# A change to a kernel

A Trainium2 kernel in raw Bass. Each change is traced through the code before it is run; then its result is given, and at the end why.

## The inputs

From the reference program:

~~~python
kernel_name = 'mk_cond_seq_d2_seqx_r8_99d3f7'
~~~

The reference program's inputs, by name, type and shape:

~~~text
x: float32 [8, 256, 128]
itok_B_34_63: int32 [8]
fside_Bx16xSxS_0: float32 [8, 16, 256, 256]
itok_B_0_15: int32 [8]
mask_Bx1xSxS_bk0: bool [8, 1, 256, 256]
L0_cond_W_ada: float32 [128, 256]
L0_cond_b_ada: float32 [256]
L0_cond_Wq: float32 [128, 128]
L0_cond_bq: float32 [128]
L0_cond_Wk: float32 [128, 128]
L0_cond_bk: float32 [128]
L0_cond_Wv: float32 [128, 128]
L0_cond_bv: float32 [128]
L0_cond_Wo: float32 [128, 128]
L0_cond_bo: float32 [128]
L0_cond_W1: float32 [128, 512]
L0_cond_b1: float32 [512]
L0_cond_W2: float32 [512, 128]
L0_cond_b2: float32 [128]
L0_cond_g2: float32 [128]
L0_cond_beta2: float32 [128]
L1_cond_down_W: float32 [32, 128]
L1_cond_down_b: float32 [32]
L1_cond_up_W: float32 [128, 32]
L1_cond_up_b: float32 [128]
L1_cond_expert_W: float32 [16, 32, 32]
L1_cond_expert_b: float32 [16, 32]
L1_cond_domain_emb: float32 [16, 32]
L1_cond_ln_gamma: float32 [128]
L1_cond_ln_beta: float32 [128]
~~~

## The kernel

This version passes the check below. Parts that the changes do not touch are left out, as marked.

~~~python
import concourse.bass as bass
from concourse import mybir
from contextlib import ExitStack
def cond_seq_kernel(nc, x, tstep, fside, domain, mask, wts, cols, rows, down, up, expert,
                    identf, identb, out):
    fp32 = mybir.dt.float32
    bf16 = mybir.dt.bfloat16
    i32 = mybir.dt.int32
    u8 = mybir.dt.uint8
    ALU = mybir.AluOpType
    ACT = mybir.ActivationFunctionType
    B, S, D = x.shape
    H = fside.shape[1]
    HD = D // H
    P = 128
    QT = S // P
    FF = 4
    A = down.shape[1]
    NE = 16
    G = 4
    NG = H // G
    QS = float(HD) ** -0.5
    EPS = 1e-5
    MASKED = -3.0e38
    RING = 8
# ... lines 26 to 39 stand in the diff
    with ctx:
        def sb(name, shape, dt=fp32):
            return ctx.enter_context(nc.sbuf_tensor(name, shape, dt))
        def sem(name):
            return ctx.enter_context(nc.semaphore(name))
        wts_sb = sb("wts_sb", [P, wts.shape[1]])
        WQ, WK, WV, WO = (wts_sb[:, i * D:(i + 1) * D] for i in range(4))
# ... lines 47 to 49 left out
        cols_sb = sb("cols_sb", [P, cols.shape[1]])
# ... lines 51 to 54 left out
        rows_sb = sb("rows_sb", [P, 3, D])
        down_sb = sb("down_sb", [P, A])
        up_sb = sb("up_sb", [A + 1, D])
        idf = sb("idf", [P, P])
# ... lines 59 to 66 stand in the diff
        qkf = sb("qkf", [P, 2, S])
        parts = sb("parts", [P, 2, NPARTS, S], bf16)
        qk_rest = sb("qk_rest", [P, 2, S])
# ... lines 70 to 74 left out
        F = sb("F", [P, RING, G, QT, S])
        mx = sb("mx", [P, 2, QT, H])
        nanfix = sb("nanfix", [P, 2, QT, H])
        PT = sb("PT", [P, NPT, QT, S])
        ctxA = sb("ctxA", [P, NG, S])
        csum = sb("csum", [P, QT, H])
        ctxn = sb("ctxn", [P, QT, D])
        ctxT = sb("ctxT", [P, S])
# ... lines 83 to 89 stand in the diff
        th = sb("th", [P, FF, S])
        x3T = sb("x3T", [P, B, S])
        hid = sb("hid", [A, B, S])
        ghid = hid
        expert_sb = PT[0:A + 1, :, :, :].rearrange("p n t s -> p (n t s)")[:, 0:expert.shape[1]]
        eoT = PT[0:A + 1, 0:4, :, :].rearrange("p n t s -> p (n t) s")
        emb = sb("emb", [P, 8, B])
        emb_i = sb("emb_i", [P, B], i32)
        dom_i = sb("dom_i", [A + 1, B], i32)
        dom = sb("dom", [A + 1, 6, B])
        ada = sb("ada", [P, 2, B])
        qbias = sb("qbias", [P, 1])
        wsel = sb("wsel", [A, B, A])
# ... lines 103 to 109 stand in the diff
        SB = banks[0:2]
        ZB = banks[2:4]
        CB = banks[4]
        MA, MB, MC = banks[5:8]
        GROUPS = [(i, i + 1) for i in range(0, B - 2, 2)] + [(B - 2,), (B - 1,)]
        SHARED = 2
        EB = ZB[0]
# ... lines 117 to 119 left out
        def turned_ctx_banks(c):
            return SB if c == B - 1 else (MB, MC)
# ... lines 122 to 134 stand in the diff
        x_in = [sem(f"x_in{i}") for i in range(B)]
        mask_in = [sem(f"mask_in{i}") for i in range(2)]
        f_in = [sem(f"f_in{i}") for i in range(RING)]
# ... lines 138 to 141 left out
        STEPS = range(-1, B + 1)
        def item(n, back):
            return n - back if 0 <= n - back < B else None
        def turning(n, h):
            s = H * n + h - LAG
            return (s // H, s % H) if 0 <= s < B * H else None
# ... lines 148 to 180 stand in the diff
                sp.dma_start(x_sb[:, b, :, :], x[b].rearrange("(t p) d -> p t d", p=P)).then_inc(x_in[b], 16)
            def load_mask(b):
                if b >= 2:
                    sp.wait_ge(sm["maskb_ready"], b - 1)
                sp.dma_start(mask_sb[:, b % 2, :, :],
                             mask[b, 0].rearrange("(t p) k -> p t k", p=P)).then_inc(mask_in[b % 2], 16)
            def load_bias(b, g):
                r = (b * NG + g) % RING
                if b >= 2:
                    sp.wait_ge(sm["turned"], H * (b - 2) + G * (g + 1))
                sp.dma_start(F[:, r, :, :, :],
                             fside[b, G * g:G * (g + 1)].rearrange("h (t p) k -> p h t k", p=P)
                             ).then_inc(f_in[r], 16)
            sp.dma_start(emb_i[:, :], tstep.rearrange("(o b) -> o b", o=1).to_broadcast([P, B])
# ... lines 195 to 201 left out
            sp.dma_start(dom_i[:, :], domain.rearrange("(o b) -> o b", o=1).to_broadcast([A + 1, B])
# ... lines 203 to 207 left out
            sp.dma_start(rows_sb[:, :, :], rows.rearrange("(o r) d -> o r d", o=1).to_broadcast([P, 3, D])
                         ).then_inc(sm["rows_in"], 16)
            sp.dma_start(expert_sb, expert).then_inc(sm["expert_in"], 16)
            for b in range(B):
# ... lines 212 to 222 left out
                if b >= 2:
                    sp.wait_ge(sm["scores_done"], H * (b - 1))
                sp.wait_ge(parts_out[1], 16 * NPARTS * (b + 1))
                for h0, h1, done in ((0, G, sm["first_in"]), (G, H, k_in[0])) if b == 0 else ((0, H, k_in[b % 2]),):
                    sp.dma_start(kstack[0:KROWS, b % 2, h0:h1, :].rearrange("p h s -> p (h s)"),
                                 kparts_dram[b % 2].rearrange("j i d h s -> (j i d) (h s)")[:, h0 * S:h1 * S]
                                 ).then_inc(done, 16)
# ... lines 230 to 236 left out
                for g in range(2 if b == 0 else 1, NG):
# ... lines 238 to 242 left out
            for q in (2, 3, 0, 1, 4):
                b0, nb = GROUPS[q][0], len(GROUPS[q])
                if q < SHARED:
                    sp.wait_ge(sm["y_ready"], q + 1)
                else:
                    sp.wait_ge(sm["last_ready"], QT * (b0 + nb - 2 * SHARED))
                sp.dma_start(out[b0:b0 + nb].rearrange("b (t p) d -> p (b t) d", p=P),
                             y[:, b0:b0 + nb, :, :].rearrange("p b t d -> p (b t) d")
                             ).then_inc(sm["out_done"], 16)
# ... lines 252 to 257 stand in the diff
            def nan_fix(n):
                if n >= 2:
                    pool.wait_ge(sm["rsum_fixed"], n - 1)
                pool.wait_ge(sm["scores_read"], H * (n + 1))
                pool.tensor_scalar(nanfix[:, n % 2, :, :], mx[:, n % 2, :, :], 2.0, 0.0,
                                   ALU.mult, ALU.mult).then_inc(sm["nan_ready"], 1)
            def qk_rest_out(b):
                pool.wait_ge(sm["qk_ready"], 4 * (b + 1))
                if b >= 1:
                    pool.wait_ge(sm["part2_ready"], b + 1)
                pool.tensor_tensor(out=qk_rest[:, :, :], in0=qkf[:, :, :], in1=parts[:, :, 0, :],
                                   op=ALU.subtract).then_inc(sm["rest_ready"], 1)
            def qk_part3(b, w):
# ... lines 271 to 276 stand in the diff
                pool.memset(eoT[A:A + 1, :, :], 1.0).then_inc(sm["pads_set"], 1)
                pool.wait_ge(sm["pads_set"], 1)
            def gamma_beta(j):
                yt = y[:, 2 * j:2 * j + 2, :, :].rearrange("p b t d -> p (b t) d")
                pool.wait_ge(sm["y_norm"], 2 * QT * (j + 1))
                pool.tensor_tensor(out=yt, in0=yt, in1=rows_sb[:, 1:2, :].to_broadcast([P, 2 * QT, D]),
                                   op=ALU.mult).then_inc(sm["y_step"], 1)
                pool.wait_ge(sm["y_step"], j + 1)
                pool.tensor_tensor(out=yt, in0=yt, in1=rows_sb[:, 2:3, :].to_broadcast([P, 2 * QT, D]),
# ... lines 286 to 302 stand in the diff
            nc.scalar.activation(emb[:, 3, :], emb[:, 2, :], ACT.Sin).then_inc(sm["emb_sin"], 1)
            act.wait_ge(sm["emb_sin"], 1)
            nc.scalar.activation(emb[:, 4, :], emb[:, 3, :], ACT.Exp, scale=-1.0).then_inc(sm["emb_exp"], 1)
            act.wait_ge(sm["cols_in"], 16)
            nc.scalar.activation(qbias[:, :], col(BQ), ACT.Copy, scale=QS)
            def x1T_out(b):
                act.wait_ge(sm["t1_done"], b + 1)
                act.wait_ge(sm["ada_ready"], 2)
                if b >= 2:
                    act.wait_ge(sm["vp_done"], b - 1)
                nc.scalar.activation(x1T[:, b % 2, :], MA[:, 0:S], ACT.Identity, bias=ada[:, 1, b:b + 1],
                                     scale=ada[:, 0, b:b + 1]).then_inc(sm["x1T_ready"], 1)
            def residual_out(b):
                act.wait_ge(sm["x1T_ready"], b + 1)
                if b >= 3:
                    act.wait_ge(sm["o_done"], b - 2)
                nc.scalar.activation(x1bT[:, b % 3, :], x1T[:, b % 2, :], ACT.Identity, bias=col(BO)
                                     ).then_inc(sm["x1bT_ready"], 1)
            def mask_bias(b):
                act.wait_ge(mask_in[b % 2], 16 * (b // 2 + 1))
                if b >= 2:
                    act.wait_ge(sm["scores_done"], H * (b - 1))
                nc.scalar.activation(maskb[:, b % 2, :, :], mask_sb[:, b % 2, :, :], ACT.Copy,
                                     scale=MASKED).then_inc(sm["maskb_ready"], 1)
            def qk_out(b):
                if b >= 1:
                    act.wait_ge(sm["qkp_done"], 2 * b + 2)
# ... lines 330 to 332 left out
                for w, src, bias, scale in ((1, MA[:, S:2 * S], col(BK), 1.0),
                                            (0, q_bank(b)[:, 0:S], qbias[:, :], QS)):
                    if b == 0:
                        act.wait_ge(sm["qkp_done"], 2 - w)
                    for dst in (qkf[:, w, :], parts[:, w, 0, :]):
                        nc.scalar.activation(dst, src, ACT.Identity, bias=bias, scale=scale
                                             ).then_inc(sm["qk_ready"], 1)
            def first_q_stack(b):
# ... lines 341 to 344 left out
                for h0, h1, done in ((0, G, sm["first_in"]), (G, H, q_in[0])):
                    for j in range(NPARTS):
                        act.dma_start(qstack[j * NPARTS * HD:(j + 1) * NPARTS * HD, 0, h0:h1, :]
                                      .rearrange("p h s -> p (h s)"),
                                      qparts_dram[0].rearrange("i d h s -> (i d) (h s)")[:, h0 * S:h1 * S]
                                      ).then_inc(done, 16)
            def probs(c, h):
                k = H * c + h
                act.wait_ge(sm["turned"], k + 1)
                if k == 0:
                    act.wait_ge(sm["wsel_mm"], 1)
# ... lines 356 to 362 stand in the diff
                    act.wait_ge(sm["tc_done"], 2 * c)
                nc.scalar.activation(ctxA[:, 2 * j:2 * j + 2, :],
                                     CB[:, :].rearrange("p (g q) -> p g q", g=2), ACT.Copy
                                     ).then_inc(sm["ctxA_ready"], 1)
            def ctxT_out(c):
                act.wait_ge(sm["tc2_done"], c + 1)
                if c >= 1:
                    act.wait_ge(sm["o_done"], c)
                nc.scalar.activation(ctxT[:, :], MB[:, 0:S], ACT.Copy).then_inc(sm["ctxT_ready"], 1)
            def x2_out(c):
                act.wait_ge(sm["o_done"], c + 1)
                if c >= 2:
                    act.wait_ge(sm["ff2_done"], c - 1)
                nc.scalar.activation(x2[:, c % 2, :, :], MC[:, 0:S].rearrange("p (t d) -> p t d", t=QT),
                                     ACT.Copy).then_inc(sm["x2_ready"], 1)
            def hT_out(c):
# ... lines 379 to 381 left out
                nc.scalar.activation(hT[:, :], MB[:, S:2 * S], ACT.Identity, bias=col(BETA2), scale=col(G2)
                                     ).then_inc(sm["hT_ready"], 1)
            def th_out(c, j):
# ... lines 385 to 387 left out
                nc.scalar.activation(th[:, 2 * j:2 * j + 2, :], u[:, 2 * j:2 * j + 2, :], ACT.Tanh,
                                     scale=0.851).then_inc(sm["th_ready"], 1)
            def x3_out(c):
                act.wait_ge(sm["ff2_done"], c + 1)
                nc.scalar.activation(x3T[:, c, :], MA[:, 0:S], ACT.Identity, bias=col(B2)
                                     ).then_inc(sm["x3_ready"], 1)
            def hid_out(c):
                act.wait_ge(sm["dn_done"], c + 1)
                nc.scalar.activation(hid[:, c, :], MA[0:A, S:2 * S], ACT.Identity, bias=col(DOWNB, 1, A)
                                     ).then_inc(sm["hid_ready"], 1)
            def gelu(j):
                for b in GROUPS[j]:
                    act.wait_ge(sm["hid_ready"], b + 1)
                    nc.scalar.activation(ghid[:, b, :], hid[:, b, :], ACT.Gelu).then_inc(sm["ghid_ready"], 1)
            def eo_out(j):
                act.wait_ge(sm["eo_done"], j + 1)
                act.wait_ge(sm["ctx_done"], NG * B)
                for b in GROUPS[j]:
                    nc.scalar.activation(eoT[0:A, b, :], EB[0:A, (b % 2) * S:(b % 2 + 1) * S], ACT.Identity,
                                         bias=bsel[:, b:b + 1]).then_inc(sm["eo_ready"], 1)
            def norm3_out(j):
                act.wait_ge(sm["nmr_ready"], 1)
# ... lines 410 to 416 stand in the diff
                     5: [(residual_out, -1)], 9: [(mask_bias, -1)], 10: [(x3_out, 2), (ctxT_out, 1)],
                     12: [(x2_out, 1)], 13: [(hid_out, 2)]}
            y2, z = B - 2, B - 1
            drain = {(-1, 10): [(first_q_stack, 0)],
                     (B, 3): [(hT_out, y2)],
                     (B, 5): [(gelu, 0), (th_out, y2, 0), (ctxT_out, z), (th_out, y2, 1), (eo_out, 0),
                              (x2_out, z), (gelu, 1), (eo_out, 1), (gelu, 2), (x3_out, y2), (hT_out, z), (eo_out, 2),
                              (hid_out, y2), (gelu, 3), (th_out, z, 0), (eo_out, 3), (th_out, z, 1),
# ... lines 425 to 430 stand in the diff
                    w = using(n, h)
                    if w is not None and w[1] % 2 == 1:
                        ctxA_out(w[0], w[1] // 2)
                    for f, back in table.get(h, []) if n < B else []:
                        c = item(n, back)
                        if c is not None:
# ... lines 437 to 440 left out
        def _(dve):
            def stats1(t0, t1):
                for t in range(t0, t1):
                    if t % QT == 0:
                        dve.wait_ge(x_in[t // QT], 16)
                    nc.vector.bn_stats(st1[:, t, :], x_sb[:, t // QT, t % QT, :]).then_inc(sm["stats1"], 1)
                for t in range(t0, t1):
                    dve.wait_ge(sm["stats1"], t0 + t + 1)
                    nc.vector.bn_aggr(mv1[:, t, :], st1[:, t, :]).then_inc(sm["stats1"], 1)
# ... lines 450 to 453 left out
            nc.vector.tensor_scalar(emb[:, 1, :], emb[:, 0, :], RESCALE / STEPS_T, None, ALU.mult
                                    ).then_inc(sm["emb_x"], 1)
            dve.wait_ge(sm["emb_x"], 2)
            nc.vector.tensor_scalar(emb[:, 0, :], emb[:, 1, :], col(FREQ), None, ALU.mult
# ... lines 458 to 464 left out
            link(nc.vector.tensor_scalar(emb[:, 1, :], emb[:, 0, :], 1.0 / 6.283185307179586, col(PHASE),
                                         ALU.mult, ALU.add))
            link(nc.vector.tensor_scalar(emb[:, 2, :], emb[:, 1, :], ROUND, ROUND, ALU.add, ALU.subtract))
            for tau in (TAU1, TAU2, TAU3):
                link(nc.vector.scalar_tensor_tensor(emb[:, 0, :], emb[:, 2, :], -tau, emb[:, 0, :],
                                                    ALU.mult, ALU.add))
            nc.vector.tensor_scalar(emb[:, 1, :], col(PHASE).to_broadcast([P, B]), 6.283185307179586, None,
                                    ALU.mult).then_inc(sm["emb_x"], 1)
            dve.wait_ge(sm["emb_x"], 4)
            nc.vector.tensor_tensor(out=emb[:, 5, :], in0=emb[:, 0, :], in1=emb[:, 1, :], op=ALU.add
                                    ).then_inc(sm["emb_x"], 1)
            dve.wait_ge(sm["emb_x"], 5)
            nc.vector.tensor_scalar(emb[:, 2, :], emb[:, 5, :], 3.1415925, -3.1415925, ALU.min, ALU.max
                                    ).then_inc(sm["emb_x"], 1)
# ... lines 479 to 500 stand in the diff
                                    ).then_inc(sm["ada_ready"], 1)
            nc.vector.tensor_scalar(ada[:, 1, :], MC[:, B:2 * B], col(BADA_H), None, ALU.add
# ... lines 503 to 511 left out
            dlink(nc.vector.tensor_scalar(dom[:, 1, :], dom[:, 0, :], 0.0, float(NE - 1), ALU.max, ALU.min))
            dlink(nc.vector.tensor_tensor(out=dom[:, 2, :], in0=dom[:, 0, :], in1=dom[:, 1, :],
                                          op=ALU.is_equal))
            dlink(nc.vector.tensor_scalar(dom[:, 3, :], dom[:, 1, :], col(ECOL, 1, E1), None, ALU.is_equal))
# ... lines 516 to 522 stand in the diff
                nc.vector.tensor_tensor(out=qk_rest[:, w, :], in0=qkf[:, w, :], in1=parts[:, w, 0, :],
                                        op=ALU.subtract).then_inc(sm["rest_ready"], 1)
                dve.wait_ge(sm["rest_ready"], k + 1)
                nc.vector.tensor_copy(parts[:, w, 1, :], qk_rest[:, w, :]).then_inc(sm["part2_ready"], 1)
                dve.wait_ge(sm["part2_ready"], k + 1)
# ... lines 528 to 536 stand in the diff
                                  ).then_inc(sm["wsel_ready"], 1)
            nc.vector.tensor_copy(bsel[:, :], MC[0:A, A * B:A * B + B]).then_inc(sm["wsel_ready"], 1)
            def scores(n, h):
                r = (n * NG + h // G) % RING
                dve.wait_ge(sm["scores_done"], H * n + h + 1)
                if h % G == 0:
                    dve.wait_ge(f_in[r], 16 * ((n * NG + h // G) // RING + 1))
                if h == 0 and n >= 2:
                    dve.wait_ge(sm["nan_ready"], n - 1)
                for t in range(QT):
                    last = nc.vector.tensor_tensor_reduce(
                        out=F[:, r, h % G, t, :], in0=SB[h % 2][:, t * S:(t + 1) * S], in1=F[:, r, h % G, t, :],
                        scale=1.0, scalar=-3.4e38, op0=ALU.add, op1=ALU.max,
                        accum_out=mx[:, n % 2, t, h:h + 1])
                last.then_inc(sm["scores_read"], 1)
            def center(n, h):
                r = (n * NG + h // G) % RING
                dve.wait_ge(sm["scores_read"], H * n + h + 1)
# ... lines 555 to 561 stand in the diff
                dve.wait_ge(sm["ones_set"], 2)
                if b >= 2:
                    dve.wait_ge(sm["ctx_done"], NG * (b - 1))
                for t in range(QT):
                    last = nc.vector.tensor_tensor(
                        out=vaug[:, b % 2, t, :, 0:HD],
                        in0=MA[:, t * D:(t + 1) * D].rearrange("p (h d) -> p h d", h=H),
                        in1=rows_sb[:, 0, :].rearrange("p (h d) -> p h d", h=H), op=ALU.add)
                last.then_inc(sm["v_ready"], 1)
            def norm_ctx(c):
                dve.wait_ge(sm["tc_done"], 2 * (c + 1))
                dve.wait_ge(sm["nan_ready"], c + 1)
                if c >= 1:
                    dve.wait_ge(sm["tc2_done"], c)
                tb = [bank[:, :].rearrange("p (h e) -> p h e", h=H) for bank in turned_ctx_banks(c)]
                for t in range(QT):
                    last = nc.vector.tensor_tensor(out=csum[:, t, :], in0=tb[t][:, :, HD],
                                                   in1=nanfix[:, c % 2, t, :], op=ALU.add)
                last.then_inc(sm["rsum_fixed"], 1)
# ... lines 581 to 583 left out
                for t in range(QT):
                    last = nc.vector.tensor_tensor(
                        out=ctxn[:, t, :].rearrange("p (h d) -> p h d", h=H), in0=tb[t][:, :, 0:HD],
                        in1=csum[:, t, :].unsqueeze(2).to_broadcast([P, H, HD]), op=ALU.mult)
                last.then_inc(sm["ctxn_ready"], 1)
            def stats2(c):
                dve.wait_ge(sm["x2_ready"], c + 1)
                if c >= 1:
                    dve.wait_ge(sm["z2_ready"], c)
                for t in range(QT):
                    nc.vector.bn_stats(st2[:, t, :], x2[:, c % 2, t, :]).then_inc(sm["stats2"], 1)
# ... lines 595 to 613 stand in the diff
                if c >= 1:
                    dve.wait_ge(sm["ff2_done"], c)
                nc.vector.tensor_tensor(out=u[:, 2 * j:2 * j + 2, :],
                                        in0=(MB, MC)[j][:, :].rearrange("p (f s) -> p f s", f=2),
                                        in1=col(B1 + 2 * j, 2).unsqueeze(2).to_broadcast([P, 2, S]),
                                        op=ALU.add).then_inc(sm["u_ready"], 1)
            def halve_w2(n):
                dve.wait_ge(sm["w2_in"], 16)
                nc.vector.tensor_scalar(W2, W2, 0.5, None, ALU.mult).then_inc(sm["w2_halved"], 1)
            def g_out(c, j):
                dve.wait_ge(sm["th_ready"], 2 * c + j + 1)
                uu = u[:, 2 * j:2 * j + 2, :]
                nc.vector.scalar_tensor_tensor(uu, th[:, 2 * j:2 * j + 2, :], 1.0, uu, ALU.add, ALU.mult
# ... lines 627 to 630 left out
            def group_tiles(q):
                k0 = QT * GROUPS[q][0]
                return range(k0, k0 + QT * len(GROUPS[q]))
            def up_tile(q, i):
                return UB[q][:, (i % (2 * QT)) * D:(i % (2 * QT) + 1) * D]
            def norm3_stats(q):
                dve.wait_ge(sm["up_done"], q + 1)
                tiles = group_tiles(q)
                for i in tiles:
                    nc.vector.bn_stats(st3[:, i, :], up_tile(q, i)).then_inc(sm["st3_step"], 1)
# ... lines 641 to 693 stand in the diff
                        if c is not None and not (f is qk_part2 and c == 0):
                            f(c)
# ... lines 696 to 698 left out
        def _(pe):
            mm = nc.tensor.matmul
            def turn(dst, src, start=True, stop=True):
                return mm(dst, src, idf[:, :], start=start, stop=stop, is_transpose=True)
            def turn_z1(b):
                pe.wait_ge(sm["z1_ready"], b + 1)
                if b == 0:
                    pe.wait_ge(sm["idf_in"], 16)
                if b >= 2:
                    pe.wait_ge(sm["v_ready"], b - 1)
                if b >= 4:
                    pe.wait_ge(sm["hid_ready"], b - 3)
                for t in range(QT):
                    last = turn(MA[:, t * P:(t + 1) * P], z1[:, b % 2, t, :])
                last.then_inc(sm["t1_done"], 1)
            def project_qk(b):
                pe.wait_ge(sm["x1T_ready"], b + 1)
                mm(MA[:, S:2 * S], WK, x1T[:, b % 2, :], start=True, stop=True).then_inc(sm["qkp_done"], 1)
                mm(q_bank(b)[:, 0:S], WQ, x1T[:, b % 2, :], start=True, stop=True).then_inc(sm["qkp_done"], 1)
            def project_v(b):
                pe.wait_ge(sm["qk_ready"], 4 * min(b + 2, B))
                for t in range(QT):
                    last = mm(MA[:, t * D:(t + 1) * D], x1T[:, b % 2, t * P:(t + 1) * P], WV, start=True, stop=True)
                last.then_inc(sm["vp_done"], 1)
            def score(n, h):
                bank = SB[h % 2]
                if h == 0:
                    pe.wait_ge(sm["maskb_ready"], n + 1)
# ... lines 727 to 729 left out
                if h == (G if n == 0 else 0):
                    pe.wait_ge(q_in[n % 2], 16 * NPARTS * (n // 2 + 1))
                    pe.wait_ge(k_in[n % 2], 16 * (n // 2 + 1))
                if H * n + h >= 2:
                    pe.wait_ge(sm["scores_read"], H * n + h - 1)
                mm(bank[:, :], idb[:, :], maskb[:, n % 2, :, :].rearrange("p t s -> p (t s)"),
                   start=True, stop=False)
                for t in range(QT):
                    last = mm(bank[:, t * S:(t + 1) * S], qstack[0:KROWS, n % 2, h, t * P:(t + 1) * P],
                              kstack[0:KROWS, n % 2, h, :], start=False, stop=(t == QT - 1))
                last.then_inc(sm["scores_done"], 1)
# ... lines 741 to 747 stand in the diff
                for kt in range(QT):
                    for t in range(QT):
                        last = turn(bank[:, kt * S + t * P:kt * S + (t + 1) * P],
                                    F[:, r, h % G, t, kt * P:(kt + 1) * P])
                last.then_inc(sm["turned"], 1)
            def context(c, g):
                pe.wait_ge(sm["probs_ready"], H * c + G * (g + 1))
                if g == 0:
                    pe.wait_ge(sm["v_ready"], c + 1)
                if g % 2 == 0 and NG * c + g >= 2:
                    pe.wait_ge(sm["ctxA_ready"], (NG * c + g) // 2)
                for kt in range(QT):
                    for j in range(G):
                        h = G * g + j
                        last = mm(CB[32 * j:32 * j + 32, (g % 2) * S:(g % 2 + 1) * S],
                                  vaug[:, c % 2, kt, h, :], PT[:, (H * c + h) % NPT, kt, :],
                                  start=(kt == 0), stop=(kt == QT - 1))
                last.then_inc(sm["ctx_done"], 1)
            def turn_ctx(c):
# ... lines 767 to 769 left out
                else:
                    if c < B - 1:
                        pe.wait_ge(sm["u_ready"], 2 * c)
                    else:
                        pe.wait_ge(sm["scores_read"], H * B)
                for t in range(QT):
                    for g in range(NG):
                        last = turn(turned_ctx_banks(c)[t][:, g * P:(g + 1) * P], ctxA[:, g, t * P:(t + 1) * P])
                    last.then_inc(sm["tc_done"], 1)
            def turn_ctxn(c):
                pe.wait_ge(sm["ctxn_ready"], c + 1)
                if c == B - 1:
                    pe.wait_ge(sm["u_ready"], 2 * c - 1)
                for t in range(QT):
                    last = turn(MB[:, t * P:(t + 1) * P], ctxn[:, t, :])
                last.then_inc(sm["tc2_done"], 1)
            def out_project(c):
                pe.wait_ge(sm["ctxT_ready"], c + 1)
                pe.wait_ge(sm["x1bT_ready"], c + 1)
                if c == B - 1:
                    pe.wait_ge(sm["u_ready"], 2 * c)
                for t in range(QT):
                    o = MC[:, t * D:(t + 1) * D]
                    mm(o, ctxT[:, t * P:(t + 1) * P], WO, start=True, stop=False)
                    last = turn(o, x1bT[:, c % 3, t * P:(t + 1) * P], start=False, stop=True)
                last.then_inc(sm["o_done"], 1)
            def turn_z2(c):
                pe.wait_ge(sm["z2_ready"], c + 1)
                for t in range(QT):
                    last = turn(MB[:, S + t * P:S + (t + 1) * P], z2[:, t, :])
                last.then_inc(sm["t2_done"], 1)
            def ff1(c, j):
                if j == 0:
                    pe.wait_ge(sm["hT_ready"], c + 1)
                else:
                    pe.wait_ge(sm["x2_ready"], c + 1)
                for i in range(2):
                    f = 2 * j + i
                    last = mm((MB, MC)[j][:, i * S:(i + 1) * S], W1[:, f * P:(f + 1) * P], hT[:, :],
                              start=True, stop=True)
                last.then_inc(sm["ff1_done"], 1)
            def ff2(c):
# ... lines 812 to 814 left out
                pe.wait_ge(sm["v_ready"], min(c + 3, B))
                for f in range(FF):
                    mm(MA[:, 0:S], W2[:, f * P:(f + 1) * P], u[:, f, :], start=(f == 0), stop=False)
                for t in range(QT):
                    last = turn(MA[:, t * P:(t + 1) * P], x2[:, c % 2, t, :], start=False, stop=(t == QT - 1))
                last.then_inc(sm["ff2_done"], 1)
# ... lines 821 to 840 left out
            def expert(j):
                if j == 0:
                    pe.wait_ge(sm["probs_ready"], H * B)
                else:
                    pe.wait_ge(sm["eo_ready"], GROUPS[j][0])
                for b in GROUPS[j]:
                    pe.wait_ge(sm["ghid_ready"], b + 1)
                    last = mm(EB[0:A, (b % 2) * S:(b % 2 + 1) * S], wsel[:, b, :], ghid[:, b, :],
                              start=True, stop=True)
                last.then_inc(sm["eo_done"], 1)
            def up_project(j):
                if j == 0:
                    pe.wait_ge(sm["up_in"], 16)
                    pe.wait_ge(sm["pads_set"], 1)
                    pe.wait_ge(sm["probs_ready"], H * B)
                if j == 1:
                    pe.wait_ge(sm["ctxn_ready"], B)
# ... lines 858 to 861 left out
                for b in GROUPS[j]:
                    pe.wait_ge(sm["eo_ready"], b + 1)
                    for t in range(QT):
                        o = UB[j][:, (b % 2 * QT + t) * D:(b % 2 * QT + t + 1) * D]
                        mm(o, eoT[:, b, t * P:(t + 1) * P], up_sb[:, :], start=True, stop=False)
                        last = turn(o, x3T[:, b, t * P:(t + 1) * P], start=False, stop=True)
                last.then_inc(sm["up_done"], 1)
            table = {0: [(turn_z1, -1)], 2: [(turn_z2, 2), (project_qk, -1)], 4: [(lambda c: ff1(c, 0), 2)],
                     5: [(lambda c: ff1(c, 1), 2), (project_v, 0)], 8: [(turn_ctx, 1)],
                     10: [(ff2, 2), (turn_ctxn, 1)], 12: [(out_project, 1)], 13: [(down_project, 2)]}
            y2, z = B - 2, B - 1
            drain = {(B, 3): [(turn_z2, y2)],
                     (B, 5): [(ff1, y2, 0), (turn_ctx, z), (ff1, y2, 1), (turn_ctxn, z), (expert, 0),
                              (out_project, z), (up_project, 0), (expert, 1), (ff2, y2), (up_project, 1),
                              (turn_z2, z), (expert, 2), (down_project, y2), (ff1, z, 0), (ff1, z, 1),
                              (expert, 3), (up_project, 2), (up_project, 3), (ff2, z), (down_project, z),
                              (expert, 4), (up_project, 4)]}
            for n in STEPS:
                for h in range(H):
                    c = item(n, 0)
                    if c is not None:
                        score(c, h)
                    t = turning(n, h)
                    if t is not None:
                        turn_scores(*t)
                    w = using(n, h)
                    if w is not None:
                        context(*w)
                    for f, back in table.get(h, []) if n < B else []:
                        c = item(n, back)
                        if c is not None and not (f in (turn_z1, project_qk) and c == 0):
# ... lines 893 to 895 left out
def kernel(**inputs):
# ... lines 897 to 904 left out
    B, S, D = a["x"].shape
    H = a["fside_Bx16xSxS_0"].shape[1]
    A = a["L1_cond_down_W"].shape[0]
    NE = a["L1_cond_expert_W"].shape[0]
    P, half = 128, D // 2
# ... lines 910 to 917 left out
    by_dim = lambda v: v.reshape(*v.shape[:-1], H, D // H).swapaxes(-1, -2).reshape(v.shape)
# ... lines 919 to 938 left out
    for name, v in arrays.items():
        v = np.ascontiguousarray(v)
        named[f"in_{name}"] = v
        args.append(nc.dram_tensor(f"in_{name}", v.shape, mybir.dt.from_np(v.dtype), kind="ExternalInput").ap())
# ... lines 943 to 946 left out
~~~

## The check

Each version is built for the chip and then run in the instruction-level simulator with its race detector on. The run must end, and the outputs must be finite and agree with the reference within bounds. A version can fail by a data race, a semaphore race, a deadlock, NaN or inf, wrong values, a read of memory that it has not written, or a refusal by the build. The simulator fills memory that was never written with NaN and refuses most reads of bytes that still belong to an earlier tile. The race detector takes semaphore waits and drains, with what follows from them, as order. Queue order serves between TensorE's matmuls and transposes, except in the row-tile case below; on another engine it does not order a compute instruction's write after an earlier compute instruction's read, whatever the distance. It also counts as data races, when nothing orders them, two engines on one PSUM bank and 32-partition quadrant, reads included; two matmuls from different row tiles of one tiling mode into one bank and quadrant; and two Pool instructions in which different Q7 cores both read or both write the same 16 partitions, the cores being counted from each operand's start partition. A wait on an engine's compute instruction covers its earlier compute instructions. Most reads of SBUF or PSUM bytes last written under another tensor's name are refused, padding included.

## Change 1, to the kernel above

~~~diff
--- before.py
+++ after.py
@@ -26,14 +26,13 @@
     NPT = 8
     NPARTS = 3
     KROWS = NPARTS * NPARTS * HD
+    EARLY = 3 * QT
     LAG = 4
     TAU1 = 6.28125
     TAU2 = 0.0019350051879882812
     TAU3 = 6.283185307179586 - TAU1 - TAU2
     RESCALE, STEPS_T = 4000.0, 100.0
     ROUND = 12582912.0
-    ROUNDS = 3
-    MAGIC = float(0x5F3759DF)
     qparts_dram = nc.dram_tensor("qparts_dram", [2, NPARTS, HD, H, S], bf16).ap()
     kparts_dram = nc.dram_tensor("kparts_dram", [2, NPARTS, NPARTS, HD, H, S], bf16).ap()
     ctx = ExitStack()
@@ -59,8 +58,9 @@
         idb = sb("idb", [P, P], bf16)
         x_sb = sb("x_sb", [P, B, QT, D])
         st1 = sb("st1", [P, B * QT, 6])
+        exponent = sb("exponent", [P, 1])
         mv1 = sb("mv1", [P, B * QT, 2])
-        nt1 = sb("nt1", [P, 4, B * QT])
+        rstd1 = sb("rstd1", [P, B * QT])
         z1 = sb("z1", [P, 2, QT, D])
         x1T = sb("x1T", [P, 2, S])
         x1bT = sb("x1bT", [P, 3, S])
@@ -83,7 +83,7 @@
         x2 = sb("x2", [P, 2, QT, D])
         st2 = sb("st2", [P, QT, 6])
         mv2 = sb("mv2", [P, 2, QT, 2])
-        nt2 = sb("nt2", [P, 4, QT])
+        rstd2 = sb("rstd2", [P, QT])
         z2 = sb("z2", [P, QT, D])
         hT = sb("hT", [P, S])
         u = sb("u", [P, FF, S])
@@ -103,7 +103,7 @@
         bsel = sb("bsel", [A, B])
         st3 = sb("st3", [P, B * QT, 6])
         mv3 = sb("mv3", [P, B * QT, 2])
-        nt3 = sb("nt3", [P, 4, B * QT])
+        rstd3 = sb("rstd3", [P, B * QT])
         nmr3 = sb("nmr3", [P, B * QT])
         y = x_sb
         banks = [ctx.enter_context(nc.psum_tensor(f"bank{i}", [P, 512], fp32)) for i in range(8)]
@@ -122,13 +122,13 @@
         names = """w_in w2_in w2_halved cols_in rows_in down_in up_in expert_in idf_in idb_in
             t_in dom_in ones_set pads_set first_in
             emb_x emb_sin emb_exp emb_silu ada_mm ada_ready dom_ready wsel_mm wsel_ready
-            stats1 y1_seed nt1_step z1_ready t1_done x1T_ready x1bT_ready qkp_done qk_ready
+            exponent_set eps_added stats1 rstd1_ready z1_ready t1_done x1T_ready x1bT_ready qkp_done qk_ready
             rest_ready part2_ready parts_ready
-            vp_done v_ready maskb_ready scores_done scores_read centered
+            vp_done v_ready maskb_ready scores_done scores_read vec_centered pool_centered act_centered
             nan_ready turned probs_ready ctx_done ctxA_ready tc_done rsum_fixed rsum_inv
-            ctxn_ready tc2_done ctxT_ready o_done x2_ready stats2 y2_seed nt2_step z2_ready
+            ctxn_ready tc2_done ctxT_ready o_done x2_ready stats2 rstd2_ready z2_ready
             t2_done hT_ready ff1_done u_ready th_ready g_ready ff2_done x3_ready dn_done hid_ready
-            ghid_ready eo_done eo_ready up_done st3_step y3_seed nt3_step y_step y_ready
+            ghid_ready eo_done eo_ready up_done st3_step rstd3_ready y_step y_ready
             nmr_ready y_norm last_step last_ready
             out_done""".split()
         sm = {n: sem(n) for n in names}
@@ -148,33 +148,14 @@
         def using(n, h):
             s = H * n + h - LAG - (G - 1) - 2
             return (s // H, s % H // G) if 0 <= s < B * H and s % G == 0 else None
-        def newton_seed(dve, mv, nt, stats_sem, seed_sem, v0, s0, n):
-            dve.wait_ge(stats_sem, v0)
-            nc.vector.tensor_scalar(nt[:, 2, :], mv, EPS, None, ALU.add).then_inc(seed_sem, 1)
-            dve.wait_ge(seed_sem, s0 + 1)
-            nc.vector.tensor_scalar(nt[:, 0, :], nt[:, 2, :], -0.5, None, ALU.mult).then_inc(seed_sem, 1)
-            nc.vector.tensor_scalar(nt[:, 3, :].bitcast(i32), nt[:, 2, :].bitcast(i32), 1, None,
-                                    ALU.logical_shift_right).then_inc(seed_sem, 1)
-            dve.wait_ge(seed_sem, s0 + 3)
-            nc.vector.tensor_scalar(nt[:, 1, :].bitcast(i32), nt[:, 3, :].bitcast(i32), -1.0, MAGIC,
-                                    ALU.mult, ALU.add).then_inc(seed_sem, 1)
-        def newton_round(dve, nt, step_sem, k):
-            if k:
-                dve.wait_ge(step_sem, 3 * k)
-            nc.vector.tensor_tensor(out=nt[:, 2, :], in0=nt[:, 1, :], in1=nt[:, 1, :],
-                                    op=ALU.mult).then_inc(step_sem, 1)
-            dve.wait_ge(step_sem, 3 * k + 1)
-            nc.vector.tensor_tensor(out=nt[:, 3, :], in0=nt[:, 2, :], in1=nt[:, 0, :],
-                                    op=ALU.mult).then_inc(step_sem, 1)
-            dve.wait_ge(step_sem, 3 * k + 2)
-            nc.vector.scalar_tensor_tensor(nt[:, 1, :], nt[:, 3, :], 1.5, nt[:, 1, :],
-                                           ALU.add, ALU.mult).then_inc(step_sem, 1)
-        def newton_steps(dve, nt, seed_sem, s0, step_sem, k0):
-            dve.wait_ge(seed_sem, s0)
-            for r in range(ROUNDS):
-                newton_round(dve, nt, step_sem, k0 + r)
-        NSTEP = 3 * ROUNDS
-        NSEED = 4
+        CENTER_ENGINE = ('vec', 'pool', 'vec', 'act')
+        def center_engine(h):
+            return CENTER_ENGINE[h % len(CENTER_ENGINE)]
+        def centered_by(k):
+            period = len(CENTER_ENGINE)
+            by = center_engine(k)
+            each = CENTER_ENGINE.count(by)
+            return sm[by + "_centered"], k // period * each + CENTER_ENGINE[:k % period + 1].count(by)
         @block.sync
         def _(sp):
             def load_x(b):
@@ -252,6 +233,7 @@
             sp.wait_ge(sm["out_done"], 16 * len(GROUPS))
         @block.gpsimd
         def _(pool):
+            pool.memset(exponent[:, :], -0.5).then_inc(sm["exponent_set"], 1)
             pool.memset(vaug[:, :, :, :, :], 0.0).then_inc(sm["ones_set"], 1)
             pool.wait_ge(sm["ones_set"], 1)
             pool.memset(vaug[:, :, :, :, HD:HD + 1], 1.0).then_inc(sm["ones_set"], 1)
@@ -271,6 +253,31 @@
                 pool.wait_ge(sm["part2_ready"], b + 2)
                 pool.tensor_tensor(out=parts[:, w, 2, :], in0=qk_rest[:, w, :], in1=parts[:, w, 1, :],
                                    op=ALU.subtract).then_inc(sm["parts_ready"], 1)
+            def center(n, h):
+                r = (n * NG + h // G) % RING
+                pool.wait_ge(sm["scores_read"], H * n + h + 1)
+                z = F[:, r, h % G, :, :]
+                pool.tensor_tensor(out=z, in0=z, in1=mx[:, n % 2, :, h:h + 1].to_broadcast([P, QT, S]),
+                                   op=ALU.subtract).then_inc(sm["pool_centered"], 1)
+            eps_added = [0]
+            def rstd_of(dst, var, done):
+                eps_added[0] += 1
+                pool.tensor_scalar(dst, var, EPS, None, ALU.add).then_inc(sm["eps_added"], 1)
+                pool.wait_ge(sm["eps_added"], eps_added[0])
+                pool.tensor_tensor(out=dst, in0=dst, in1=exponent[:, :].to_broadcast(list(dst.shape)),
+                                   op=ALU.pow).then_inc(done, 1)
+            def rstd1_out(t0, t1):
+                pool.wait_ge(sm["stats1"], 2 * t1)
+                rstd_of(rstd1[:, t0:t1], mv1[:, t0:t1, 1], sm["rstd1_ready"])
+            def rstd2_out(c):
+                pool.wait_ge(sm["stats2"], 2 * QT * (c + 1))
+                if c >= 1:
+                    pool.wait_ge(sm["z2_ready"], c)
+                rstd_of(rstd2[:, :], mv2[:, c % 2, :, 1], sm["rstd2_ready"])
+            def rstd3_out(q):
+                k0, k1 = QT * GROUPS[q][0], QT * (GROUPS[q][-1] + 1)
+                pool.wait_ge(sm["st3_step"], 2 * k1)
+                rstd_of(rstd3[:, k0:k1], mv3[:, k0:k1, 1], sm["rstd3_ready"])
             def eo_ones(n):
                 pool.wait_ge(sm["ctx_done"], NG * B)
                 pool.wait_ge(sm["nan_ready"], B)
@@ -286,17 +293,28 @@
                                    op=ALU.add).then_inc(sm["y_ready"], 1)
             table = {3: [(qk_rest_out, -1)],
                      6: [(lambda b: qk_part3(b, 1), -1), (lambda b: qk_part3(b, 0), -1)],
-                     15: [(nan_fix, 0)]}
-            for n in STEPS:
+                     14: [(rstd2_out, 1)], 15: [(nan_fix, 0)]}
+            pool.wait_ge(sm["exponent_set"], 1)
+            for t0, t1 in ((0, QT), (QT, EARLY), (EARLY, B * QT)):
+                rstd1_out(t0, t1)
+            for n in range(-1, B):
                 for h in range(H):
                     c = item(n, 0)
+                    if c is not None and center_engine(h) == "pool":
+                        center(c, h)
                     for f, back in table.get(h, []):
                         c = item(n, back)
-                        if c is not None and (c > 0 or f is nan_fix):
+                        if c is not None and (back != -1 or c > 0):
                             f(c)
             eo_ones(B)
-            for j in range(SHARED):
-                gamma_beta(j)
+            rstd2_out(B - 1)
+            rstd3_out(0)
+            rstd3_out(1)
+            gamma_beta(0)
+            gamma_beta(1)
+            rstd3_out(2)
+            rstd3_out(3)
+            rstd3_out(4)
         @block.scalar
         def _(act):
             act.wait_ge(sm["emb_x"], 6)
@@ -356,7 +374,15 @@
                 if k >= NPT:
                     act.wait_ge(sm["ctx_done"], (k - NPT) // G + 1)
                 nc.scalar.activation(PT[:, k % NPT, :, :], ZB[k % 2][:, :].rearrange("p (t q) -> p t q", t=QT),
-                                     ACT.Exp).then_inc(sm["probs_ready"], 1)
+                                     ACT.Exp, scale=(-1.0 if center_engine(h) == "act" else 1.0)
+                                     ).then_inc(sm["probs_ready"], 1)
+            def center(n, h):
+                r = (n * NG + h // G) % RING
+                act.wait_ge(sm["scores_read"], H * n + h + 1)
+                for t in range(QT):
+                    z = F[:, r, h % G, t, :]
+                    last = nc.scalar.activation(z, z, ACT.Identity, bias=mx[:, n % 2, t, h:h + 1], scale=-1.0)
+                last.then_inc(sm["act_centered"], 1)
             def ctxA_out(c, j):
                 act.wait_ge(sm["ctx_done"], NG * c + 2 * (j + 1))
                 if c >= 1:
@@ -410,7 +436,7 @@
                 for i in range(2 * QT * j, 2 * QT * (j + 1)):
                     t = i % (2 * QT)
                     nc.scalar.activation(y[:, i // QT, i % QT, :], UB[j][:, t * D:(t + 1) * D], ACT.Identity,
-                                         bias=nmr3[:, i:i + 1], scale=nt3[:, 1, i:i + 1]
+                                         bias=nmr3[:, i:i + 1], scale=rstd3[:, i:i + 1]
                                          ).then_inc(sm["y_norm"], 1)
             table = {0: [(x1T_out, -1)], 2: [(hT_out, 2), (qk_out, -1)],
                      6: [(lambda c: th_out(c, 0), 2)], 7: [(lambda c: th_out(c, 1), 2)],
@@ -425,6 +451,9 @@
                               (x3_out, z), (hid_out, z), (gelu, 4), (norm3_out, 0), (eo_out, 4), (norm3_out, 1)]}
             for n in STEPS:
                 for h in range(H):
+                    c, at = item((H * n + h - 1) // H, 0), (h - 1) % H
+                    if c is not None and center_engine(at) == "act":
+                        center(c, at)
                     t = turning(n, h)
                     if t is not None:
                         probs(*t)
@@ -479,22 +508,17 @@
             def norm1(b):
                 if b >= 2:
                     dve.wait_ge(sm["t1_done"], b - 1)
-                dve.wait_ge(sm["nt1_step"], NSTEP * (1 if b == 0 else 2))
+                dve.wait_ge(sm["rstd1_ready"], 1 if b == 0 else 2 if b * QT < EARLY else 3)
                 for t in range(QT):
                     k = b * QT + t
                     last = nc.vector.tensor_scalar(z1[:, b % 2, t, :], x_sb[:, b, t, :], mv1[:, k, 0:1],
-                                                   nt1[:, 1, k:k + 1], ALU.subtract, ALU.mult)
+                                                   rstd1[:, k:k + 1], ALU.subtract, ALU.mult)
                 last.then_inc(sm["z1_ready"], 1)
             stats1(0, QT)
-            newton_seed(dve, mv1[:, 0:QT, 1], nt1[:, :, 0:QT], sm["stats1"], sm["y1_seed"], 2 * QT, 0, QT)
-            dve.wait_ge(sm["y1_seed"], NSEED)
-            newton_round(dve, nt1[:, :, 0:QT], sm["nt1_step"], 0)
-            newton_round(dve, nt1[:, :, 0:QT], sm["nt1_step"], 1)
             dve.wait_ge(sm["emb_exp"], 1)
             link(nc.vector.tensor_scalar(emb[:, 5, :], emb[:, 4, :], 1.0, None, ALU.add))
             link(nc.vector.reciprocal(emb[:, 6, :], emb[:, 5, :]))
             link(nc.vector.tensor_tensor(out=emb[:, 7, :], in0=emb[:, 3, :], in1=emb[:, 6, :], op=ALU.mult))
-            newton_round(dve, nt1[:, :, 0:QT], sm["nt1_step"], 2)
             norm1(0)
             dve.wait_ge(sm["ada_mm"], 1)
             nc.vector.tensor_scalar(ada[:, 0, :], MC[:, 0:B], col(BADA_S), 1.0, ALU.add, ALU.add
@@ -516,7 +540,6 @@
             dlink(nc.vector.tensor_tensor(out=dom[:, 4, :], in0=dom[:, 3, :], in1=dom[:, 2, :], op=ALU.mult))
             dlink(nc.vector.tensor_scalar(dom[A:E1, 4, :], dom[A:E1, 2, :], -1.0, 1.0, ALU.mult, ALU.add))
             assert dchain[0] == 6
-            EARLY = 3 * QT
             stats1(QT, EARLY)
             for k, w in enumerate((1, 0)):
                 dve.wait_ge(sm["qk_ready"], 2 * (k + 1))
@@ -528,9 +551,6 @@
                 nc.vector.tensor_tensor(out=parts[:, w, 2, :], in0=qk_rest[:, w, :], in1=parts[:, w, 1, :],
                                         op=ALU.subtract).then_inc(sm["parts_ready"], 1)
             stats1(EARLY, B * QT)
-            newton_seed(dve, mv1[:, QT:, 1], nt1[:, :, QT:], sm["stats1"], sm["y1_seed"],
-                        2 * B * QT, NSEED, (B - 1) * QT)
-            newton_steps(dve, nt1[:, :, QT:], sm["y1_seed"], 2 * NSEED, sm["nt1_step"], ROUNDS)
             dve.wait_ge(sm["wsel_mm"], 1)
             nc.vector.tensor_copy(wsel[:, :, :].rearrange("a b o -> a o b"),
                                   MC[0:A, 0:A * B].rearrange("a (o b) -> a o b", b=B)
@@ -555,7 +575,7 @@
                 for t in range(QT):
                     z = F[:, r, h % G, t, :]
                     last = nc.vector.tensor_scalar(z, z, mx[:, n % 2, t, h:h + 1], None, ALU.subtract)
-                last.then_inc(sm["centered"], 1)
+                last.then_inc(sm["vec_centered"], 1)
             def v_out(b):
                 dve.wait_ge(sm["vp_done"], b + 1)
                 dve.wait_ge(sm["rows_in"], 16)
@@ -595,19 +615,13 @@
                 for t in range(QT):
                     dve.wait_ge(sm["stats2"], 2 * QT * c + QT + t)
                     nc.vector.bn_aggr(mv2[:, c % 2, t, :], st2[:, t, :]).then_inc(sm["stats2"], 1)
-                newton_seed(dve, mv2[:, c % 2, :, 1], nt2, sm["stats2"], sm["y2_seed"], 2 * QT * (c + 1),
-                            NSEED * c, QT)
-            def round2(c, r):
-                if r == 0:
-                    dve.wait_ge(sm["y2_seed"], NSEED * (c + 1))
-                newton_round(dve, nt2, sm["nt2_step"], ROUNDS * c + r)
             def norm2(c):
-                dve.wait_ge(sm["nt2_step"], NSTEP * (c + 1))
+                dve.wait_ge(sm["rstd2_ready"], c + 1)
                 if c >= 1:
                     dve.wait_ge(sm["t2_done"], c)
                 for t in range(QT):
                     last = nc.vector.tensor_scalar(z2[:, t, :], x2[:, c % 2, t, :], mv2[:, c % 2, t, 0:1],
-                                                   nt2[:, 1, t:t + 1], ALU.subtract, ALU.mult)
+                                                   rstd2[:, t:t + 1], ALU.subtract, ALU.mult)
                 last.then_inc(sm["z2_ready"], 1)
             def u_out(c, j):
                 dve.wait_ge(sm["ff1_done"], 2 * c + j + 1)
@@ -641,53 +655,44 @@
                 for i in tiles:
                     dve.wait_ge(sm["st3_step"], tiles.start + i + 1)
                     nc.vector.bn_aggr(mv3[:, i, :], st3[:, i, :]).then_inc(sm["st3_step"], 1)
-            RUNS = [(0, QT * (B - 1)), (QT * (B - 1), QT * B)]
-            def norm3_seed(r):
-                t0, t1 = RUNS[r]
-                newton_seed(dve, mv3[:, t0:t1, 1], nt3[:, :, t0:t1], sm["st3_step"], sm["y3_seed"], 2 * t1,
-                            NSEED * r, t1 - t0)
-            def norm3_rounds(r):
-                t0, t1 = RUNS[r]
-                newton_steps(dve, nt3[:, :, t0:t1], sm["y3_seed"], NSEED * (r + 1), sm["nt3_step"], ROUNDS * r)
             def norm3_offset(m):
-                dve.wait_ge(sm["nt3_step"], NSTEP)
-                nc.vector.scalar_tensor_tensor(nmr3[:, 0:m], mv3[:, 0:m, 0], -1.0, nt3[:, 1, 0:m],
+                dve.wait_ge(sm["rstd3_ready"], SHARED)
+                nc.vector.scalar_tensor_tensor(nmr3[:, 0:m], mv3[:, 0:m, 0], -1.0, rstd3[:, 0:m],
                                                ALU.mult, ALU.mult).then_inc(sm["nmr_ready"], 1)
             def norm3_gamma(q):
+                dve.wait_ge(sm["st3_step"], 2 * group_tiles(q).stop)
                 for i in group_tiles(q):
                     nc.vector.scalar_tensor_tensor(y[:, i // QT, i % QT, :], up_tile(q, i), mv3[:, i, 0:1],
                                                    rows_sb[:, 1, :], ALU.subtract, ALU.mult
                                                    ).then_inc(sm["last_step"], 1)
-            def norm3_beta(q, r):
-                dve.wait_ge(sm["nt3_step"], NSTEP * (r + 1))
+            def norm3_beta(q):
+                dve.wait_ge(sm["rstd3_ready"], q + 1)
                 for i in group_tiles(q):
                     dve.wait_ge(sm["last_step"], i - 2 * QT * SHARED + 1)
                     yt = y[:, i // QT, i % QT, :]
-                    nc.vector.scalar_tensor_tensor(yt, yt, nt3[:, 1, i:i + 1], rows_sb[:, 2, :],
+                    nc.vector.scalar_tensor_tensor(yt, yt, rstd3[:, i:i + 1], rows_sb[:, 2, :],
                                                    ALU.mult, ALU.add).then_inc(sm["last_ready"], 1)
-            table = {0: [(lambda c: round2(c, 2), 2), (norm2, 2)], 4: [(lambda c: u_out(c, 0), 2)],
+            table = {0: [(norm2, 2)], 4: [(lambda c: u_out(c, 0), 2)],
                      5: [(qk_part2, -1)], 6: [(lambda c: u_out(c, 1), 2), (v_out, 0)],
                      7: [(lambda c: g_out(c, 0), 2)], 8: [(lambda c: g_out(c, 1), 2)],
-                     9: [(norm_ctx, 1)], 12: [(norm1, -2)], 13: [(stats2, 1)],
-                     14: [(lambda c: round2(c, 0), 1)], 15: [(lambda c: round2(c, 1), 1)]}
+                     9: [(norm_ctx, 1)], 12: [(norm1, -2)], 13: [(stats2, 1)]}
             y2, z = B - 2, B - 1
             drain = {(0, 15): [(halve_w2, 0)],
-                     (B, 0): [(round2, y2, 2), (norm2, y2), (u_out, y2, 0), (norm_ctx, z), (u_out, y2, 1), (g_out, y2, 0),
-                              (g_out, y2, 1), (stats2, z), (round2, z, 0), (round2, z, 1), (round2, z, 2),
+                     (B, 0): [(norm2, y2), (u_out, y2, 0), (norm_ctx, z), (u_out, y2, 1), (g_out, y2, 0),
+                              (g_out, y2, 1), (stats2, z),
                               (norm2, z), (norm3_stats, 0), (norm3_stats, 1), (u_out, z, 0), (u_out, z, 1),
-                              (g_out, z, 0), (g_out, z, 1), (norm3_stats, 2), (norm3_stats, 3), (norm3_seed, 0),
-                              (norm3_rounds, 0), (norm3_offset, 2 * QT * SHARED), (norm3_gamma, 2),
-                              (norm3_gamma, 3), (norm3_beta, 2, 0), (norm3_beta, 3, 0),
-                              (norm3_stats, 4), (norm3_seed, 1), (norm3_gamma, 4), (norm3_rounds, 1),
-                              (norm3_beta, 4, 1)]}
+                              (g_out, z, 0), (g_out, z, 1), (norm3_offset, 2 * QT * SHARED),
+                              (norm3_stats, 2), (norm3_stats, 3), (norm3_gamma, 2),
+                              (norm3_gamma, 3), (norm3_beta, 2), (norm3_beta, 3),
+                              (norm3_stats, 4), (norm3_gamma, 4), (norm3_beta, 4)]}
             for n in STEPS:
                 for h in range(H):
                     c = item(n, 0)
                     if c is not None:
                         scores(c, h)
-                        if h >= 1:
+                        if h >= 1 and center_engine(h - 1) == "vec":
                             center(c, h - 1)
-                        if h == H - 1:
+                        if h == H - 1 and center_engine(h) == "vec":
                             center(c, h)
                     for f, back in table.get(h, []) if n < B else []:
                         c = item(n, back)
@@ -741,7 +746,7 @@
             def turn_scores(c, h):
                 k = H * c + h
                 bank = ZB[k % 2]
-                pe.wait_ge(sm["centered"], k + 1)
+                pe.wait_ge(*centered_by(k))
                 if k >= 2:
                     pe.wait_ge(sm["probs_ready"], k - 1)
                 r = (c * NG + h // G) % RING
~~~

### Trace

1. The hunks in order.
- Constants: `EARLY` moves up; `ROUNDS` and `MAGIC` go.
- Tiles: `nt1/nt2/nt3` become `rstd1/rstd2/rstd3`; `exponent` [P,1] is new.
- Semaphores: seven seed/step/`centered` names go; `exponent_set`, `eps_added`, three `rstd*_ready` and three `*_centered` arrive.
- Helpers: the Newton helpers go; `center_engine` and `centered_by` arrive.
- Pool: memset of `exponent`, `center`, `rstd_of`, three callers, table entry 14, range `-1..B-1`, new tail.
- ACT: `center` with scale -1, `Exp` scale -1 for those heads, `rstd3` as scale.
- DVE: norms wait on `rstd*_ready`; `center` for even heads only; the drain is reordered.
- PE: `turn_scores` waits `centered_by(k)`.

2. Sizes. The code implies H=16, QT=2 (two 256-column halves in a 512 bank), and NG=4. `GROUPS` has five entries, as the output loop over `(2, 3, 0, 1, 4)` says, so B=8. SBUF shrinks: each `nt` held four rows and each `rstd` holds one; `exponent` adds 4 bytes. Semaphores rise by one. No space question remains.

3. Does `centered_by` count right? The period is 4. k=0 gives vec 1, k=1 pool 1, k=2 vec 2, k=3 act 1. For k=21, 21//4*1+1 = 6: Pool heads 1, 5, 9, 13, 17, 21, the sixth. For k=127, act 31+1 = 32. DVE runs `center(c, h-1)` for even h-1, and head 14 comes at h=15; head 15 is act. ACT at (n,h) takes head h-1. At (n,0), (16n-1)//16 = n-1, so head 15 of the previous item; at (8,0) that is item 7, and at (8,1) `item(8,0)` is None. At (0,0) the quotient is -1, None. Each semaphore has one incrementing engine in order, so every count is met by one set of increments.

4. Values of the ACT heads. `Identity` with scale -1 and bias mx writes mx - z, and the exponential with scale -1 restores exp(z - mx). The test in `probs` uses the same h as the centring. A masked score near -3e38 gives a difference near 3e38, still finite in fp32, and its exponential is 0. `nan_fix` reads mx itself, whose sign is unchanged. The values agree.

5. Data order for F and mx. Pool and ACT wait `scores_read` at 16n+h+1 before touching head h, which covers both DVE writes of F and mx. PE waits for the head's own engine; ACT increments on its second activation, and a wait covers the first. Can `scores(n,h)` overwrite mx before Pool or ACT of n-2 has read it? Columns are per head. At each h%4==0 DVE waits `f_in[r]`, whose load waited `turned >= H*(b-2)+G*(g+1)`, and `turned` follows the centring of all four heads. For n=2, g=0: `turned >= 4` includes act head 3. `nan_fix` remains covered by `nan_ready`. The chain closes both reuse hazards, the DMA reload included.

6. `rstd_of`: the add writes dst, Pool waits `eps_added` at its own running number, then the power reads dst in place. All operands start at partition 0, so each core touches its own partitions. `exponent` is written by memset and `exponent_set` is waited first. GpSimd works in SBUF here, no PSUM operand. The power op with a broadcast exponent is arithmetic between two SBUF tensors; the Trainium skill does not say which ALU ops that engine refuses, so this stays as a residual doubt. The value is (var+EPS)^-0.5, as wanted.

7. `rstd1`. `stats1` leaves 2*t1 increments: 4, 12, 32. Pool waits exactly those. `norm1(0)` waits 1; b=1 and b=2 wait 2, tiles 2..5, below 6; b=3 on wait 3. Mean reads of `mv1` follow through Pool's wait on `stats1`. Does Pool's third wait block anything DVE needs first? Before that point DVE handles item 0's parts itself, and Pool skips c==0 for back -1, so there is no cycle.

8. `rstd2`. Pool at (n,14) does c=n-1, waiting `stats2` 4(c+1) from DVE at (n,13), and `z2_ready >= c`, so `norm2(c-1)` has read `rstd2`. `norm2(n-2)` at (n,0) waits n-1, supplied at (n-1,14). `stats2(c)` rewriting slot c%2 of `mv2` follows `z2_ready >= c`; that follows `norm2(c-1)`, later on Pool's chain than `rstd2_out(c-2)`. `norm2`'s read of the means is covered by the Pool wait on `stats2`.

9. Could Pool at (n,14) stall in a ring? `stats2(n-1)` needs x2, so `out_project` at PE 12, `ctxT_out` at ACT 10, `norm_ctx` at DVE 9, and `nan_ready >= n`, given at Pool (n-1,15). PE at 12 turns head 8; ACT at 12 centres head 11. Pool's last centring, head 13, precedes step 14. Earlier, Pool's head 5 sits behind `qk_rest_out` at 3, fed by ACT at 2; head 9 sits behind `qk_part3`, fed by DVE at 5, where PE only needs turns of heads up to 1. No ring.

10. The tail. `eo_ones` needs `ctx_done` 32, PE at (8,5), with every centring already reachable; `norm_ctx(z)` needs PE and Pool's `nan_fix(7)`, which comes before `eo_ones`. Then `rstd2_out(7)` follows `stats2(z)`, and `norm2(z)` waits 8. `rstd3_out(0)` and `(1)` wait `st3_step` 8 and 16 from stats run right after `norm2(z)`. `norm3_offset` waits 2, covering tiles 0..7. ACT's read of `rstd3` is ordered by `nmr_ready`.

11. `norm3_beta(2)` waits 3, which Pool gives after `gamma_beta(1)`, needing `y_norm` 8, hence ACT `norm3_out(1)` behind `eo_out(4)`. That needs `expert(4)`, then `down_project(z)` and `ff2(z)`, fed by `g_out(z)`, earlier on DVE. Waits at lines 858 to 861 are left out, but `expert(4)` stands before `up_project(4)`, so only earlier projections matter; in the old order they already finished before `nmr_ready` could rise.

12. The removed seed wait ordered `mv3` before `norm3_gamma`. The new wait replaces it: group 2 needs 24, group 3 needs 28, group 4 needs 32, each reached by the stats before it. `rstd3_out(3)` and `(4)` wait 28 and 32; `norm3_beta(q)` waits q+1, then `last_step`.

13. Forecast: the riskiest new access is reuse of mx columns after Pool and ACT reads, closed by `f_in` through `turned`. No hazard stays open; only acceptance of the power op is unproved. The version is expected to pass.

Verdict before the run: it passes the check (chance of passing: 86 in 100).

### Result

The version passed the check.

## Why change 1 passed

A near version failed with a data race:

~~~text
RaceCondition: Single-core race (core 0)
READ(mv3) without proper synchronization with prior op WRITE(mv3) which is DVE instruction #890, but this READ is only synchronized with DVE instructions through #889.
Prior Instruction I-2456 : DVE BNStatsAggregate wait:S[st3_step]>=25 out=[dt.float32@mv3_set+24:[[32, 128], [1, 2]]] in=[dt.float32@st3_set+72:[[96, 128], [1, 6]]]  update:S[st3_step]++1
[cut]
~~~

From that version to this one:

~~~diff
--- before.py
+++ after.py
@@ -661,4 +661,5 @@
                                                ALU.mult, ALU.mult).then_inc(sm["nmr_ready"], 1)
             def norm3_gamma(q):
+                dve.wait_ge(sm["st3_step"], 2 * group_tiles(q).stop)
                 for i in group_tiles(q):
                     nc.vector.scalar_tensor_tensor(y[:, i // QT, i % QT, :], up_tile(q, i), mv3[:, i, 0:1],
~~~

The easiest place to break was the read of `mv3[:, i, 0:1]` in `norm3_gamma`. Before the change, `norm3_seed` ran ahead of it, and `newton_seed` waited on `st3_step` up to `2 * t1`: 28 for the first run, 32 for the second. The reciprocal root now runs on Pool, so that DVE wait is gone. The wait in `rstd3_out` orders Pool, and `norm3_gamma` precedes the `norm3_beta` that waits for Pool.

The near version lacked `dve.wait_ge(sm["st3_step"], 2 * group_tiles(q).stop)`. Its message names the write: `mv3_set+24` with two elements per tile is tile 12, and `st3_step>=25` is 12 + 12 + 1, so this is the first `bn_aggr` of group 3. The last earlier wait, for tile 13, is 26, which the two `bn_stats` of that group meet. That fits "through #889", with the unawaited aggregate at #890. The reader is not named; likely it is `norm3_gamma(3)` at tile 12.

With the added line, group 3 waits for 28, which includes both aggregates; groups 2 and 4 wait for 24 and 32. The deciding rule is in the message: the reader must be synchronized with the write itself. The Trainium skill's VectorE page agrees that the pipeline drain does not make a same-engine read after a write safe. No chip run is shown.

The trace in hindsight. The forecast was right. Step 12 decided it: it saw that the removed seed wait had ordered `mv3`, and counted the replacement as 24, 28 and 32, which recount correctly from tile stops 12, 14 and 16. Step 13 ranked reuse of `mx` as the riskiest access, while the near run shows that the `mv3` read was the one a missing line breaks. Step 11 rested partly on left-out lines around `up_project`. The result settles for this checker the doubt in step 6 about Pool's `ALU.pow`, and the drain order of step 11.

To carry over. When a computation moves to another engine, list the waits that leave with it, and check that each remaining same-engine reader, such as the VectorE read of `mv3` here, is still ordered after the writing instruction itself: by a wait or an explicit drain that covers it, or through another engine's wait, as the `mv1` reads are through Pool's wait on `stats1`.
